# A change to a kernel

A Trainium2 kernel in raw Bass. Each change is traced through the code before it is run; then its result is given, and at the end why.

## The inputs

From the reference program:

~~~python
kernel_name = 'mk_macaron_d2_jaxref_r8_792da3'
~~~

The reference program's inputs, by name, type and shape:

~~~text
L0_attn_x: float32 [1, 2048, 128]
L0_attn_wq: float32 [128, 128]
L0_attn_wk: float32 [128, 128]
L0_attn_wv: float32 [128, 128]
L0_attn_wo: float32 [128, 128]
L0_attn_bo: float32 [128]
L0_ffn_Wr: float32 [8, 128]
L0_ffn_W1: float32 [8, 128, 512]
L0_ffn_b1: float32 [8, 512]
L0_ffn_Wo: float32 [512, 128]
L0_ffn_bo: float32 [128]
L0_ffn_gamma: float32 [128]
L0_ffn_beta: float32 [128]
L1_attn_W: float32 [384, 128]
L1_attn_b: float32 [384]
L1_ffn_W1: float32 [512, 128]
L1_ffn_b1: float32 [512]
L1_ffn_W2: float32 [128, 512]
L1_ffn_b2: float32 [128]
~~~

## The kernel

This version passes the check below. Parts that the changes do not touch are left out, as marked.

~~~python
from contextlib import ExitStack
import concourse.bass as bass
from concourse import mybir
F32 = mybir.dt.float32
BF16 = mybir.dt.bfloat16
F16 = mybir.dt.float16
I32 = mybir.dt.int32
ALU = mybir.AluOpType
ACT = mybir.ActivationFunctionType
AX = mybir.AxisListType
P = 128
T = 2048
D = 128
NB = T // P
CH = 512
NCH = T // CH
BPC = CH // P
H = 16
DH = D // H
G = 4
NG = H // G
SCALE = float(DH) ** -0.5
E = 8
HID = 512
HT = HID // P
# ... lines 26 to 31 stand in the diff
COLS = P // SLOT
MAX_ROW = TERMS * DH
MAX_PARTS = 2
MAX_UNIT = 16384.0
VW = 32
# ... lines 37 to 39 left out
    def on(self, engine):
        self.engine = engine
        return self
# ... lines 43 to 46 left out
    def wait(self):
        if self.count:
            self.engine.wait_ge(self.semaphore, self.count)
def macaron_layers(nc, x_in, wq, wk, wv, wo, bo, wr, w1, b1, wo2, bo2, gamma, beta,
# ... lines 51 to 54 left out
    def sb(name, shape, dt=F32):
        if name not in buffers:
            buffers[name] = stack.enter_context(nc.sbuf_tensor(name, shape, dt))
        return buffers[name]
    def sem(name):
        names[0] += 1
        return stack.enter_context(nc.semaphore(f"{name}_{names[0]}"))
    with stack:
        blk = stack.enter_context(nc.Block())
        psum = stack.enter_context(nc.psum_tensor("psum", [P, 8, CH], F32))
        x_res = sb("x_res", [P, NB, D])
        ident = sb("ident", [P, P])
        ident_bf = sb("ident_bf", [P, P], BF16)
        later_keys = sb("later_keys", [P, P], BF16)
        ones_mat = sb("ones_mat", [P, P])
        xn = sb("xn", [P, NB, D])
        xn_t = sb("xn_t", [P, T])
        hidden = sb("hidden", [P, 2, HT, CH])
        parts = sb("parts", [P, 8 * 2 * CH], F16)
        x_plus = sb("x_plus", [P, NB, D])
        q_slots = sb("q_slots", [P, NG, T], F16)
        k_slots = sb("k_slots", [P, H, T], F16)
# ... lines 77 to 84 left out
        qk_bias, fb1_col = bias_cols[:, 0:2], bias_cols[:, 2:2 + HT]
        wr_t = sb("wr_t", [P, E])
# ... lines 87 to 93 stand in the diff
        beta_half = sb("beta_half", [P, D])
        rank = sb("rank", [P, E])
# ... lines 96 to 102 stand in the diff
        out_dram = out[0].rearrange("(b p) d -> p b d", p=P)
        class NormScratch:
            def __init__(self, name):
                self.stats = sb(f"{name}_stats", [P, NB, 6])
                self.mean_var = sb(f"{name}_mean_var", [P, NB, 2])
                self.v = sb(f"{name}_v", [P, NB])
                self.rstd = sb(f"{name}_rstd", [P, NB])
                self.tmp = sb(f"{name}_tmp", [P, NB])
        def norm_stats(dve, own, s, src, b0, n):
            own.wait()
            for b in range(b0, b0 + n):
                own(dve.bn_stats(s.stats[:, b, :], src[:, b, :]))
            own.wait()
            for b in range(b0, b0 + n):
                own(dve.bn_aggr(s.mean_var[:, b, :], s.stats[:, b, :]))
            own.wait()
# ... lines 119 to 133 left out
        def norm_apply(dve, s, dst, src, b):
            return dve.tensor_scalar(dst[:, b, :], src[:, b, :], s.mean_var[:, b, 0:1], s.rstd[:, b:b + 1],
                                     ALU.subtract, ALU.mult)
        def bcast_blocks(tile2d, n):
            return tile2d[:, :].rearrange("p (a d) -> p a d", a=1).broadcast_to([P, n, D])
# ... lines 139 to 147 stand in the diff
                    norm_apply(dve, scratch, xn, x_res, b).then_inc(self.ready, 1)
        class Projection:
            V_BANK = 3
            def __init__(self, w_qkv, biased, norms, order):
                self.w_qkv, self.biased, self.norms, self.order = w_qkv, biased, norms, order
                self.xnt_psum, self.xnt_ready = sem("xnt_psum"), sem("xnt_ready")
                self.proj_done, self.hi_ready, self.lo_ready = sem("proj_done"), sem("hi_ready"), sem("lo_ready")
# ... lines 155 to 164 left out
            def transposes(self, pe, n):
                self.norms.wait(pe, self.order[n])
                if n >= 2:
                    pe.wait_ge(self.xnt_ready, n)
                for i in range(BPC):
                    last = pe.transpose(self.t_bank(n)[:, i * P:(i + 1) * P], xn[:, self.order[n] * BPC + i, :], ident[:, :])
                last.then_inc(self.xnt_psum, 1)
# ... lines 172 to 219 left out
        def expert_layer(first, order, given, norms, next_norms, released=None, following=None):
            s1, s2 = NormScratch("norm"), NormScratch("norm_out")
            x_parts = parts[:, 0:4 * CH].rearrange("p (n r t) -> p n r t", n=2, r=2)
            logit = sb("logit", [P, BPC, E])
            top = sb("top", [P, BPC])
            tied = sb("tied", [P, BPC, E])
            onehot = sb("onehot", [P, NB, NPART, E], BF16)
            onehot_t = sb("onehot_t", [NPART * E, 2, CH], BF16)
# ... lines 228 to 231 left out
            MASK_BANKS, DOWN_BANK, PREP_BANK = 4, 6, 7
            xnt_psum, xhi_ready, xnt_ready = sem("xnt_psum"), sem("xhi_ready"), sem("xnt_ready")
            xlo_ready = sem("xlo_ready")
            logits_done, onehot_ready = sem("logits_done"), sem("onehot_ready")
            oht_psum, oht_ready = sem("oht_psum"), sem("oht_ready")
            mask_psum, mask_ready, xmask_ready = sem("mask_psum"), sem("mask_ready"), sem("xmask_ready")
            expert_mm, experts_done = sem("expert_mm"), sem("experts_done")
            gelu_done, down_done, y_ready = sem("gelu_done"), sem("down_done"), sem("y_ready")
            pool_pre = sem("pool_pre")
            if first:
                x_loaded = [sem(f"x_loaded{n}") for n in range(2)]
                w1_loaded = [sem(f"w1_loaded{n}") for n in range(2)]
# ... lines 244 to 251 stand in the diff
                w1_in = q_slots[:, :, :].rearrange("p a t -> p (a t)").bitcast(F32).rearrange("p (e i) -> p e i", e=E)
                taken = [0]
# ... lines 254 to 264 left out
                wmax = sb("wmax", [P, 3])
                wmax_col = sb("wmax_col", [P, 1])
                wmax_row = sb("wmax_row", [1, 1])
# ... lines 268 to 270 left out
                qk_max = sb("qk_max", [P, 3])
                qk_max_row = sb("qk_max_row", [3, 1])
                qk_max_diag = sb("qk_max_diag", [3, 3])
# ... lines 274 to 281 stand in the diff
                    return bass.AP(tensor=ap.tensor, offset=ap.offset, ap=[[0, P], [1, ap.shape[0]]])
                @blk.sync
                def _(sp):
                    w1_dram = w1.rearrange("e d i -> d e i")
                    sp.dma_start(x_res[:, 0:BPC, :], x_dram[:, 0:BPC, :]).then_inc(x_loaded[0], 16)
                    sp.dma_start(w1_in[:, 0:E // 2, :], w1_dram[:, 0:E // 2, :]).then_inc(w1_loaded[0], 16)
# ... lines 288 to 291 left out
                    for dst, src in ((bo2_bc[:, :], row(bo2)),
# ... lines 293 to 297 left out
                                     (col_in[2:2 + HT, :], fb1.rearrange("(t p) -> t p", p=P)),
                                     (w_qkv0[:, 0, :], wq), (w_qkv0[:, 1, :], wk), (w_qkv0[:, 2, :], wv),
# ... lines 300 to 305 stand in the diff
                    sp.dma_start(slot_dram[0][:, TERMS, :, :],
                                 k_slots[:, 1, :]).then_inc(rest_rows_stored, 16)
                    sp.dma_start(slot_dram[1][:, TERMS, MAX_PARTS:DH, :],
                                 k_slots[0:H * (DH - MAX_PARTS), 1, :]).then_inc(rest_rows_stored, 16)
                    sp.dma_start(slot_dram[1][:, TERMS, 0:MAX_PARTS, :],
                                 k_slots[0:H * MAX_PARTS, 0, :]).then_inc(rest_rows_stored, 16)
                    sp.wait_ge(rest_rows_stored, 16 * 3)
                    sp.wait_ge(b1_moved, 16 * NPART)
                    sp.wait_ge(later_loaded, 16 * N_LATER)
            @blk.tensor
            def _(pe):
                def transposes(n):
                    norms.wait(pe, order[n])
                    if n >= 1:
                        pe.wait_ge(oht_ready, n)
                    for i in range(BPC):
                        last = pe.transpose(psum[:, PREP_BANK, i * P:(i + 1) * P], xn[:, order[n] * BPC + i, :], ident[:, :])
                    last.then_inc(xnt_psum, 1)
# ... lines 324 to 330 stand in the diff
                    last.then_inc(logits_done, 1)
                def choices(n):
                    pe.wait_ge(onehot_ready, n + 1)
# ... lines 334 to 361 left out
                def biases(n):
                    pe.wait_ge(oht_ready, n + 1)
# ... lines 364 to 370 stand in the diff
                    if n >= 1:
                        pe.wait_ge(y_ready, n)
# ... lines 373 to 376 left out
                    for i in range(BPC):
                        for t in range(HT):
                            last = pe.matmul(psum[:, DOWN_BANK, i * D:(i + 1) * D],
                                             hidden[:, n % 2, t, i * P:(i + 1) * P], wo2_sb[:, t, :],
                                             start=(t == 0), stop=(t == HT - 1))
                    last.then_inc(down_done, 1)
# ... lines 383 to 396 stand in the diff
                    pe.matmul(psum[:, PREP_BANK, 0:2], ones_mat[:, :], abs_sum[:, :], start=True, stop=True)
# ... lines 398 to 400 left out
                    last.then_inc(total_ready, 1)
# ... lines 402 to 413 stand in the diff
                    pe.wait_ge(oht_ready, NCH)
# ... lines 415 to 499 left out
            def _(pool):
                if first:
# ... lines 502 to 508 left out
                    pool.affine_select(out=ident_bf[:, :], in_=ident_bf[:, :], compare_op=ALU.not_equal, fill=1.0,
                                       base=0, pattern=[[-1, P]], channel_multiplier=1).then_inc(masks_done, 1)
                    pool.affine_select(out=later_keys[:, :], in_=later_keys[:, :], compare_op=ALU.is_ge, fill=NEG,
                                       base=0, pattern=[[1, P]], channel_multiplier=-1).then_inc(masks_done, 1)
                    pool.iota(rank[:, :], pattern=[[-1, E]], base=E, channel_multiplier=0,
                              allow_small_or_imprecise_dtypes=True).then_inc(masks_done, 1)
# ... lines 515 to 520 stand in the diff
                    lo, hi = order[n] * BPC, (order[n] + 1) * BPC
                    norms.wait(pool, order[n])
                    pool.tensor_tensor(x_plus[:, lo:hi, :], xn[:, lo:hi, :], bcast_blocks(bo2_bc, BPC),
                                       ALU.add).then_inc(pool_pre, 1)
                    pool.tensor_tensor(x_res[:, lo:hi, :], x_res[:, lo:hi, :], bcast_blocks(beta_half, BPC),
                                       ALU.add).then_inc(pool_pre, 1)
            @blk.vector
            def _(dve):
# ... lines 529 to 538 left out
                    def per_block(ap):
                        return ap.rearrange("p (b a) -> p b a", a=1).broadcast_to([P, BPC, E])
# ... lines 541 to 577 left out
                def scale_of_w1():
                    own(dve.memset(wmax[:, :], 0.0))
                    own.wait()
                    for half in range(2):
                        dve.wait_ge(w1_loaded[half], 16)
                        own(dve.tensor_reduce(wmax[:, half:half + 1], w1_in[:, half * E // 2:(half + 1) * E // 2, :],
                                              axis=AX.XY, op=ALU.max, apply_absolute_value=True))
# ... lines 585 to 598 stand in the diff
                                          ALU.arith_shift_right))
                    own.wait()
# ... lines 601 to 653 left out
                def qk_scales(part):
                    if part == 0:
                        own(dve.memset(qk_max[:, :], 0.0))
                        own.wait()
                        own(dve.tensor_reduce(qk_max[:, 0:1], w_qkv0[:, 0:2, :], axis=AX.XY, op=ALU.max,
                                              apply_absolute_value=True))
# ... lines 660 to 674 stand in the diff
                        own(dve.tensor_tensor(qk_scale[:, 1:2], qk_scale[:, 1:2], psum[:, PREP_BANK, P + 2:P + 3],
                                              ALU.max))
# ... lines 677 to 701 left out
                for k in range(NCH * E):
# ... lines 703 to 734 left out
                        qk_scales(0)
                    if first and n == 3 and e in (2, 4):
# ... lines 737 to 742 stand in the diff
            x_parts = parts[:, 0:4 * CH].rearrange("p (n r t) -> p n r t", n=2, r=2)
            up_done, relu_done, down_done = sem("up_done"), sem("relu_done"), sem("down_done")
            pool_pre, x_ready, stored = sem("pool_pre"), sem("x_ready"), sem("stored")
# ... lines 746 to 754 left out
                def down(n):
                    if n >= 2:
                        pe.wait_ge(x_ready, n - 1)
                    pe.wait_ge(relu_done, HT * (n + 1))
                    for i in range(BPC):
                        for t in range(HT):
                            last = pe.matmul(psum[:, 6 + n % 2, i * D:(i + 1) * D],
                                             hidden[:, n % 2, t, i * P:(i + 1) * P], tw2_t[:, t, :],
                                             start=(t == 0), stop=(t == HT - 1))
                    last.then_inc(down_done, 1)
# ... lines 765 to 806 left out
            def _(pool):
                for n in range(NCH):
                    lo, hi = order[n] * BPC, (order[n] + 1) * BPC
                    norms.wait(pool, order[n])
                    pool.tensor_tensor(x_plus[:, lo:hi, :], x_res[:, lo:hi, :], bcast_blocks(fb2_half, BPC),
                                       ALU.add).then_inc(pool_pre, 1)
# ... lines 813 to 815 left out
                def low_part(n):
                    dve.wait_ge(hi_ready, n + 1)
                    dve.scalar_tensor_tensor(out=x_parts[:, n % 2, 1, :], in0=psum[:, 4 + n % 2, :], scalar=X_SCALE,
                                             in1=x_parts[:, n % 2, 0, :], op0=ALU.mult,
                                             op1=ALU.subtract).then_inc(lo_ready, 1)
# ... lines 821 to 842 left out
            def _(sp):
                if last_layer:
                    for n in range(NCH):
                        lo, hi = order[n] * BPC, (order[n] + 1) * BPC
                        sp.wait_ge(x_ready, n + 1)
                        sp.dma_start(out_dram[:, lo:hi, :], x_res[:, lo:hi, :]).then_inc(stored, 16)
                    sp.wait_ge(stored, 16 * NCH)
# ... lines 850 to 900 left out
        def attention_layer(proj, layer, projected, given, next_norms, next_given, released):
# ... lines 902 to 1182 left out
            def _(pool):
                for n in range(1, NCH):
                    pool.wait_ge(parts_stored[n % 2], 16 * 2 * TERMS * (n // 2 + 1))
                    for h in range(G):
                        load_k_rows(pool, proj.order[n], h).then_inc(k_landed[proj.order[n] - 1], 16)
            @blk.sync
            def _(sp):
# ... lines 1190 to 1215 left out
                for i in range(4):
                    sp.wait_ge(negmax_landed[i], 16 * MAX_PARTS * len(STEPS[i::4]))
            return ring_read, len(ring_no)
# ... lines 1219 to 1230 stand in the diff
        'L0_ffn_b1', 'L0_ffn_Wo', 'L0_ffn_bo', 'L0_ffn_gamma', 'L0_ffn_beta', 'L1_attn_W', 'L1_attn_b', 'L1_ffn_W1',
        'L1_ffn_b1', 'L1_ffn_W2', 'L1_ffn_b2']
# ... lines 1233 to 1248 left out
~~~

## The check

Each version is built for the chip and then run in the instruction-level simulator with its race detector on. The run must end, and the outputs must be finite and agree with the reference within bounds. A version can fail by a data race, a semaphore race, a deadlock, NaN or inf, wrong values, a read of memory that it has not written, or a refusal by the build. The simulator fills memory that was never written with NaN and refuses most reads of bytes that still belong to an earlier tile. The race detector takes semaphore waits and drains, with what follows from them, as order. Queue order serves between TensorE's matmuls and transposes, except in the row-tile case below; on another engine it does not order a compute instruction's write after an earlier compute instruction's read, whatever the distance. It also counts as data races, when nothing orders them, two engines on one PSUM bank and 32-partition quadrant, reads included; two matmuls from different row tiles of one tiling mode into one bank and quadrant; and two Pool instructions in which different Q7 cores both read or both write the same 16 partitions, the cores being counted from each operand's start partition. A wait on an engine's compute instruction covers its earlier compute instructions. Most reads of SBUF or PSUM bytes last written under another tensor's name are refused, padding included.

## Change 1, to the kernel above

~~~diff
--- before.py
+++ after.py
@@ -26,6 +26,9 @@
 X_SCALE = 4096.0
 NEG = -1.0e30
 NPART = 3
+TILES = 24
+TGROUPS = TILES // BPC
+assert TILES >= NB + E - 1
 TERMS = 3
 Q_PARTS, K_PARTS = (0, 1, 0), (0, 0, 1)
 SLOT = 32
@@ -87,7 +90,7 @@
         w1_parts = sb("w1_parts", [P, E, 2, HID], F16)
         w1_scale = sb("w1_scale", [P, 1])
         unscale = sb("unscale", [P, 1])
-        b1_parts = sb("b1_parts", [NPART * E, HID], BF16)
+        b1_parts = sb("b1_parts", [P, HID], BF16)
         wo2_sb = sb("wo2_sb", [P, HT, D])
         bo2_bc = sb("bo2_bc", [P, D])
         gamma_half = sb("gamma_half", [P, D])
@@ -96,7 +99,15 @@
         tw1_t = sb("tw1_t", [P, HT, P], F16)
         tw2_t = sb("tw2_t", [P, HT, D])
         fb2_half = sb("fb2_half", [P, D])
+        ones_bf = sb("ones_bf", [P, P], BF16)
+        earlier = sb("earlier", [P, P], BF16)
+        region_rows = sb("region_rows", [P, E], BF16)
+        tile_rank = sb("tile_rank", [P, TILES])
+        expert_no = sb("expert_no", [P, 1])
+        expert_rows = sb("expert_rows", [E, NPART * E])
+        tile_experts = sb("tile_experts", [P, TILES], BF16)
         dve_chain = Chain(sem("dve_own"))
+        sorting_set = sem("sorting_set")
         qk_scaled = sem("qk_scaled")
         slot_dram = [nc.dram_tensor(f"{n}_rows", [H, TERMS + 1, DH, T], F16, kind="Internal").ap() for n in ("q", "k")]
         x_dram = x_in[0].rearrange("(b p) d -> p b d", p=P)
@@ -139,9 +150,12 @@
         class Norms:
             def __init__(self, name, order):
                 self.ready, self.order = sem(name), order
+                self.arrived = None
             def wait(self, engine, chunk):
                 engine.wait_ge(self.ready, BPC * (self.order.index(chunk) + 1))
             def make(self, dve, own, scratch, chunk):
+                if self.arrived:
+                    dve.wait_ge(self.arrived[chunk], 16 * BPC)
                 norm_stats(dve, own, scratch, x_res, chunk * BPC, BPC)
                 norm_rstd(dve, own, scratch, 1e-5, chunk * BPC, BPC)
                 for b in range(chunk * BPC, (chunk + 1) * BPC):
@@ -244,8 +258,8 @@
                 router_loaded, later_loaded = sem("router_loaded"), sem("later_loaded")
                 N_LATER = 16
                 masks_zeroed, masks_done, slots_set = sem("masks_zeroed"), sem("masks_done"), sem("slots_set")
-                wmax_ready, wmax_turned, wmax_one, wmax_all = sem("wmax_ready"), sem("wmax_turned"), sem("wmax_one"), sem("wmax_all")
-                wr_turned, wr_ready, w1_split = sem("wr_turned"), sem("wr_ready"), sem("w1_split")
+                weights_on_pe, weights_on_dve = sem("weights_on_pe"), sem("weights_on_dve")
+                w1_split = sem("w1_split")
                 b1_split_ready, b1_moved = sem("b1_split_ready"), sem("b1_moved")
                 sums_ready, total_ready, tern_ready, tern_turned, tern_copied = (
                     sem("sums_ready"), sem("total_ready"), sem("tern_ready"), sem("tern_turned"), sem("tern_copied"))
@@ -274,8 +288,7 @@
                 qk_scale = sb("qk_scale", [P, 2])
                 qk_exponent = sb("qk_exponent", [P, 2])
                 qk_unscale = sb("qk_unscale", [P, 2])
-                qk_max_ready, qk_max_turned, qk_diag_ready, qk_max_all = (
-                    sem("qk_max_ready"), sem("qk_max_turned"), sem("qk_diag_ready"), sem("qk_max_all"))
+                qk_on_pe, qk_on_dve = sem("qk_on_pe"), sem("qk_on_dve")
                 rest_rows_stored = sem("rest_rows_stored")
             if first:
                 def row(ap):
@@ -300,6 +313,7 @@
                                      (wo_sb[:, :], wo), (bo_bc[:, :], row(bo)), (bv_bc[:, :], row(ab[2 * D:3 * D]))):
                         sp.dma_start(dst, src).then_inc(later_loaded, 16)
                     sp.wait_ge(b1_split_ready, 1)
+                    sp.wait_ge(sorting_set, 2)
                     for r in range(NPART):
                         sp.dma_start(b1_parts[r * E:(r + 1) * E, :], b1_split[:, r, :]).then_inc(b1_moved, 16)
                     sp.wait_ge(slots_set, 2)
@@ -324,7 +338,7 @@
                 def logits(n):
                     pe.wait_ge(xnt_ready, n + 1)
                     if first and n == 0:
-                        pe.wait_ge(wr_ready, 1)
+                        pe.wait_ge(weights_on_dve, 2)
                     for i in range(BPC):
                         last = pe.matmul(psum[:, PREP_BANK, i * E:(i + 1) * E], xn_t[:, n * CH + i * P:n * CH + (i + 1) * P],
                                          wr_t[:, :], start=True, stop=True)
@@ -364,7 +378,7 @@
                     if first and n == 0:
                         pe.wait_ge(b1_moved, 16 * NPART)
                     for t in range(HT):
-                        pe.matmul(psum[:, t, :], b1_parts[:, t * P:(t + 1) * P], onehot_t[:, n % 2, :],
+                        pe.matmul(psum[:, t, :], b1_parts[0:NPART * E, t * P:(t + 1) * P], onehot_t[:, n % 2, :],
                                   start=False, stop=True).then_inc(experts_done, 1)
                 def down(n):
                     pe.wait_ge(gelu_done, HT * (n + 1))
@@ -383,14 +397,14 @@
                 def weights_max():
                     pe.wait_ge(masks_done, 5)
                     pe.wait_ge(router_loaded, 32)
-                    pe.transpose(psum[:, 1, 0:E], wr_in, ident[0:E, 0:E]).then_inc(wr_turned, 1)
+                    pe.transpose(psum[:, 1, 0:E], wr_in, ident[0:E, 0:E]).then_inc(weights_on_pe, 1)
                     transposes(0)
-                    pe.wait_ge(wmax_ready, 1)
-                    pe.transpose(psum[0:1, 0, 0:P], wmax_col[:, :], ident[:, :]).then_inc(wmax_turned, 1)
+                    pe.wait_ge(weights_on_dve, 1)
+                    pe.transpose(psum[0:1, 0, 0:P], wmax_col[:, :], ident[:, :]).then_inc(weights_on_pe, 1)
                     logits(0)
-                    pe.wait_ge(wmax_one, 1)
+                    pe.wait_ge(weights_on_dve, 3)
                     pe.matmul(psum[:, 0, P:P + 1], ones_mat[0:1, :], wmax_row[:, :], start=True,
-                              stop=True).then_inc(wmax_all, 1)
+                              stop=True).then_inc(weights_on_pe, 1)
                 def other_weights_a():
                     pe.wait_ge(oht_ready, 3)
                     pe.wait_ge(sums_ready, 2)
@@ -402,12 +416,12 @@
                 def qk_scales(part):
                     if part == 0:
                         pe.wait_ge(tern_copied, 1)
-                        pe.wait_ge(qk_max_ready, 1)
-                        pe.transpose(psum[0:3, PREP_BANK, 0:P], qk_max[:, :], ident[:, :]).then_inc(qk_max_turned, 1)
+                        pe.wait_ge(qk_on_dve, 1)
+                        pe.transpose(psum[0:3, PREP_BANK, 0:P], qk_max[:, :], ident[:, :]).then_inc(qk_on_pe, 1)
                     else:
-                        pe.wait_ge(qk_diag_ready, 1)
+                        pe.wait_ge(qk_on_dve, 2)
                         pe.matmul(psum[:, PREP_BANK, P:P + 3], ones_mat[0:3, :], qk_max_diag[:, :], start=True,
-                                  stop=True).then_inc(qk_max_all, 1)
+                                  stop=True).then_inc(qk_on_pe, 1)
                 def other_weights_b():
                     pe.wait_ge(tern_ready, 2)
                     pe.wait_ge(y_ready, 2)
@@ -515,6 +529,23 @@
                     pool.memset(k_slots[:, :, :].rearrange("p h t -> p (h t)").bitcast(I32), 0).then_inc(slots_set, 1)
                     pool.wait_ge(slots_set, 1)
                     pool.memset(k_slots[0:H * MAX_PARTS, 0, :], MAX_UNIT).then_inc(slots_set, 1)
+                    pool.memset(b1_parts[:, :], 0.0).then_inc(sorting_set, 1)
+                    pool.memset(tile_experts[:, :], 0.0).then_inc(sorting_set, 1)
+                    pool.memset(ones_bf[:, :], 1.0).then_inc(sorting_set, 1)
+                    pool.memset(earlier[:, :], 1.0).then_inc(sorting_set, 1)
+                    pool.memset(region_rows[:, :], 0.0).then_inc(sorting_set, 1)
+                    pool.iota(tile_rank[:, :], pattern=[[1, TILES]], base=0, channel_multiplier=0,
+                              allow_small_or_imprecise_dtypes=True).then_inc(sorting_set, 1)
+                    pool.iota(expert_no[:, :], pattern=[[0, 1]], base=0, channel_multiplier=1,
+                              allow_small_or_imprecise_dtypes=True).then_inc(sorting_set, 1)
+                    pool.wait_ge(masks_done, 5)
+                    for r in range(NPART):
+                        pool.tensor_copy(expert_rows[:, r * E:(r + 1) * E], ident[0:E, 0:E]).then_inc(sorting_set, 1)
+                    pool.wait_ge(sorting_set, 7 + NPART)
+                    pool.affine_select(out=earlier[:, :], in_=earlier[:, :], compare_op=ALU.is_gt, fill=0.0,
+                                       base=0, pattern=[[1, P]], channel_multiplier=-1).then_inc(sorting_set, 1)
+                    pool.iota(region_rows[0:1, :], pattern=[[T, E]], base=0, channel_multiplier=0,
+                              allow_small_or_imprecise_dtypes=True).then_inc(sorting_set, 1)
                     pool.wait_ge(later_loaded, 16 * N_LATER)
                     pool.wait_ge(sums_ready, 2)
                 for n in range(NCH):
@@ -585,14 +616,14 @@
                     dve.wait_ge(router_loaded, 32)
                     own(dve.tensor_reduce(wmax[0:E, 2:3], b1_in, axis=AX.X, op=ALU.max, apply_absolute_value=True))
                     own.wait()
-                    dve.tensor_reduce(wmax_col[:, :], wmax[:, :], axis=AX.X, op=ALU.max).then_inc(wmax_ready, 1)
-                    dve.wait_ge(wr_turned, 1)
-                    dve.tensor_copy(wr_t[:, :], psum[:, 1, 0:E]).then_inc(wr_ready, 1)
-                    dve.wait_ge(wmax_turned, 1)
-                    dve.tensor_reduce(wmax_row[:, :], psum[0:1, 0, 0:P], axis=AX.X, op=ALU.max).then_inc(wmax_one, 1)
+                    dve.tensor_reduce(wmax_col[:, :], wmax[:, :], axis=AX.X, op=ALU.max).then_inc(weights_on_dve, 1)
+                    dve.wait_ge(weights_on_pe, 1)
+                    dve.tensor_copy(wr_t[:, :], psum[:, 1, 0:E]).then_inc(weights_on_dve, 1)
+                    dve.wait_ge(weights_on_pe, 2)
+                    dve.tensor_reduce(wmax_row[:, :], psum[0:1, 0, 0:P], axis=AX.X, op=ALU.max).then_inc(weights_on_dve, 1)
                     rest_of_x(0)
                     choose(0)
-                    dve.wait_ge(wmax_all, 1)
+                    dve.wait_ge(weights_on_pe, 3)
                     own(dve.tensor_scalar(wmax_col[:, :], psum[:, 0, P:P + 1], 2.0 ** -100, None, ALU.max))
                     own.wait()
                     own(dve.tensor_scalar(exponent[:, :].bitcast(I32), wmax_col[:, :].bitcast(I32), 23, None,
@@ -660,15 +691,15 @@
                         own(dve.tensor_reduce(qk_max[:, 1:2], w_qkv1[:, 0:2, :], axis=AX.XY, op=ALU.max,
                                               apply_absolute_value=True))
                         dve.tensor_reduce(qk_max[:, 2:3], bias_cols[:, 0:2], axis=AX.X, op=ALU.max,
-                                          apply_absolute_value=True).then_inc(qk_max_ready, 1)
+                                          apply_absolute_value=True).then_inc(qk_on_dve, 1)
                     elif part == 1:
-                        dve.wait_ge(qk_max_turned, 1)
+                        dve.wait_ge(qk_on_pe, 1)
                         own(dve.tensor_reduce(qk_max_row[:, :], psum[0:3, PREP_BANK, 0:P], axis=AX.X, op=ALU.max))
                         own.wait()
                         dve.tensor_scalar(qk_max_diag[:, :], ident[0:3, 0:3], qk_max_row[:, 0:1], None,
-                                          ALU.mult).then_inc(qk_diag_ready, 1)
+                                          ALU.mult).then_inc(qk_on_dve, 1)
                     else:
-                        dve.wait_ge(qk_max_all, 1)
+                        dve.wait_ge(qk_on_pe, 2)
                         own(dve.tensor_scalar(qk_scale[:, :], psum[:, PREP_BANK, P:P + 2], float(D), 2.0 ** -30,
                                               ALU.mult, ALU.max))
                         own.wait()
@@ -737,6 +768,339 @@
                         qk_scales(e // 2)
                 finish(NCH - 1)
             return y_ready, NCH
+        region_dram = nc.dram_tensor("expert_regions", [E * T, D], F32, kind="Internal").ap()
+        sorted_dram = nc.dram_tensor("sorted_rows", [TILES * P, D], F32, kind="Internal").ap()
+        def sorted_expert_layer(order, given, norms, next_norms, next_given, released):
+            s1, s2 = NormScratch("norm"), NormScratch("norm_out")
+            x_parts = parts[:, 0:4 * CH].rearrange("p (n r t) -> p n r t", n=2, r=2)
+            x_sorted = q_slots[:, :, :].rearrange("p g t -> p (g t)").bitcast(F32)[:, 0:TILES * D].rearrange(
+                "p (k d) -> p k d", d=D)
+            logit = sb("logit", [P, BPC, E])
+            top = sb("top", [P, BPC])
+            tied = sb("tied", [P, BPC, E])
+            onehot = sb("onehot", [P, NB, NPART, E], BF16)
+            before = sb("before", [P, E], BF16)
+            chunk_sum = sb("chunk_sum", [P, E])
+            place_f = sb("place_f", [P, NB])
+            place = sb("place", [P, NB], I32)
+            back_e = sb("back_e", [P, NB, E])
+            back_f = sb("back_f", [P, NB])
+            back = sb("back", [P, NB], I32)
+            tiles_i = sb("tiles_i", [E, 2], I32)
+            tiles_bf = sb("tiles_bf", [E, 1], BF16)
+            first_tile = sb("first_tile", [E, 2])
+            tile_shift = sb("tile_shift", [E, 1])
+            shift_diag = sb("shift_diag", [E, E])
+            from_first = sb("from_first", [E, TILES])
+            tile_choice = sb("tile_choice", [E, TILES])
+            tile_f = sb("tile_f", [1, TILES])
+            tile_i = sb("tile_i", [1, 2, TILES], I32)
+            T_BANKS, DOWN_BANK, LOGIT_BANK, RANK_BANK = 4, 6, 7, 6
+            xnt_psum, xnt_ready, logits_done = sem("xnt_psum"), sem("xnt_ready"), sem("logits_done")
+            onehot_ready, ranked, placed, counted = sem("onehot_ready"), sem("ranked"), sem("placed"), sem("counted")
+            table_psum, table_step, table_ready, back_ready = (
+                sem("table_psum"), sem("table_step"), sem("table_ready"), sem("back_ready"))
+            scattered = sem("scattered")
+            group_moved = [sem(f"group_moved{n}") for n in range(TGROUPS)]
+            LANDED, STORED = 16 * BPC, 16 * BPC + 16
+            sorted_psum, hi_ready, lo_ready = sem("sorted_psum"), sem("hi_ready"), sem("lo_ready")
+            experts_done, gelu_done, down_done = sem("experts_done"), sem("gelu_done"), sem("down_done")
+            joined, y_ready, y_normed, y_scaled = sem("joined"), sem("y_ready"), sem("y_normed"), sem("y_scaled")
+            arrived = [sem(f"rows_arrived{c}") for c in range(NCH)]
+            beta_added = sem("beta_added")
+            next_norms.arrived = arrived
+            def slots_of_group(n):
+                return (n % NCH) * BPC, (n % NCH + 1) * BPC
+            count_psum, first_psum, back_psum = psum[0:E, 0, 0:1], psum[0:E, 1, 0:1], psum[:, 7, 0:E]
+            expert_psum, shift_psum = psum[0:1, 2, 0:TILES], psum[0:1, 2, TILES:2 * TILES]
+            choice_psum = psum[0:NPART * E, 2, 2 * TILES:3 * TILES]
+            @blk.tensor
+            def _(pe):
+                def transposes(n):
+                    norms.wait(pe, order[n])
+                    if n >= 2:
+                        pe.wait_ge(xnt_ready, n - 1)
+                    for i in range(BPC):
+                        last = pe.transpose(psum[:, T_BANKS + n % 2, i * P:(i + 1) * P], xn[:, order[n] * BPC + i, :],
+                                            ident[:, :])
+                    last.then_inc(xnt_psum, 1)
+                def logits(n):
+                    pe.wait_ge(xnt_ready, n + 1)
+                    for i in range(BPC):
+                        last = pe.matmul(psum[:, LOGIT_BANK, i * E:(i + 1) * E],
+                                         xn_t[:, n * CH + i * P:n * CH + (i + 1) * P], wr_t[:, :], start=True, stop=True)
+                    last.then_inc(logits_done, 1)
+                def ranks(n):
+                    pe.wait_ge(onehot_ready, n + 1)
+                    if n == 0:
+                        pe.wait_ge(sorting_set, 9 + NPART)
+                    for i in range(BPC):
+                        out_i = psum[:, RANK_BANK, i * E:(i + 1) * E]
+                        pe.matmul(out_i, ones_bf[:, :], region_rows[:, :], start=True, stop=False)
+                        if n:
+                            pe.matmul(out_i, ones_bf[:, :], before[:, :], start=False, stop=False)
+                        for j in range(i):
+                            pe.matmul(out_i, ones_bf[:, :], onehot[:, n * BPC + j, 0, :], start=False, stop=False)
+                        last = pe.matmul(out_i, earlier[:, :], onehot[:, n * BPC + i, 0, :], start=False, stop=True)
+                    last.then_inc(ranked, 1)
+                def tile_table():
+                    pe.wait_ge(counted, 1)
+                    pe.matmul(count_psum, before[:, :], ones_bf[:, 0:1], start=True, stop=True).then_inc(table_psum, 1)
+                    pe.wait_ge(table_step, 1)
+                    pe.matmul(first_psum, earlier[0:E, 0:E], tiles_bf[:, :], start=True,
+                              stop=True).then_inc(table_psum, 1)
+                    pe.wait_ge(table_step, 2)
+                    pe.matmul(expert_psum, expert_no[0:E, :], tile_choice[:, :], start=True, stop=True)
+                    pe.matmul(shift_psum, tile_shift[:, :], tile_choice[:, :], start=True, stop=True)
+                    pe.matmul(choice_psum, expert_rows[:, :], tile_choice[:, :], start=True,
+                              stop=True).then_inc(table_psum, 1)
+                    pe.wait_ge(table_step, 3)
+                    pe.matmul(back_psum, ones_mat[0:E, :], shift_diag[:, :], start=True, stop=True).then_inc(table_psum, 1)
+                def sorted_transposes(n):
+                    pe.wait_ge(group_moved[n], LANDED)
+                    if n < 2:
+                        pe.wait_ge(xnt_ready, NCH)
+                    else:
+                        pe.wait_ge(lo_ready, n - 1)
+                    for i in range(BPC):
+                        last = pe.transpose(psum[:, T_BANKS + n % 2, i * P:(i + 1) * P], x_sorted[:, n * BPC + i, :],
+                                            ident[:, :])
+                    last.then_inc(sorted_psum, 1)
+                def experts(n):
+                    if n == 0:
+                        pe.wait_ge(table_ready, 2)
+                    chosen = [pe.value_load(tile_i[0:1, 0, n * BPC + i:n * BPC + i + 1], min_val=0, max_val=E - 1)
+                              for i in range(BPC)]
+                    pe.wait_ge(lo_ready, n + 1)
+                    for t in range(HT):
+                        if n >= 1:
+                            pe.wait_ge(gelu_done, HT * (n - 1) + t + 1)
+                        pe.matmul(psum[:, t, :], b1_parts[:, t * P:(t + 1) * P],
+                                  tile_experts[:, n * BPC:(n + 1) * BPC].rearrange("p (k a) -> p k a", a=1).broadcast_to(
+                                      [P, BPC, P]), start=True, stop=False)
+                        for i in range(BPC):
+                            for wp, xp in ((0, 0), (0, 1), (1, 0)):
+                                weights = w1_parts[:, bass.ds(chosen[i], 1), wp, t * P:(t + 1) * P]
+                                last = pe.matmul(psum[:, t, i * P:(i + 1) * P], weights.rearrange("p a i -> p (a i)"),
+                                                 x_parts[:, n % 2, xp, i * P:(i + 1) * P], start=False,
+                                                 stop=(i, wp) == (BPC - 1, 1))
+                        last.then_inc(experts_done, 1)
+                def down(n):
+                    pe.wait_ge(gelu_done, HT * (n + 1))
+                    if n >= 1:
+                        pe.wait_ge(y_ready, n)
+                    for i in range(BPC):
+                        for t in range(HT):
+                            last = pe.matmul(psum[:, DOWN_BANK, i * D:(i + 1) * D],
+                                             hidden[:, n % 2, t, i * P:(i + 1) * P], wo2_sb[:, t, :],
+                                             start=(t == 0), stop=(t == HT - 1))
+                    last.then_inc(down_done, 1)
+                pe.wait_ge(*released)
+                transposes(0)
+                logits(0)
+                for n in range(NCH):
+                    if n + 1 < NCH:
+                        transposes(n + 1)
+                    ranks(n)
+                    if n + 1 < NCH:
+                        logits(n + 1)
+                tile_table()
+                sorted_transposes(0)
+                for n in range(TGROUPS):
+                    experts(n)
+                    if n + 1 < TGROUPS:
+                        sorted_transposes(n + 1)
+                    if n >= 1:
+                        down(n - 1)
+                down(TGROUPS - 1)
+            @blk.scalar
+            def _(act):
+                def high_part(n):
+                    act.wait_ge(sorted_psum, n + 1)
+                    if n >= 2:
+                        act.wait_ge(experts_done, HT * (n - 1))
+                    act.activation(x_parts[:, n % 2, 0, :], psum[:, T_BANKS + n % 2, :], ACT.Copy,
+                                   scale=X_SCALE).then_inc(hi_ready, 1)
+                for n in range(NCH):
+                    act.wait_ge(xnt_psum, n + 1)
+                    act.copy(xn_t[:, n * CH:(n + 1) * CH], psum[:, T_BANKS + n % 2, :]).then_inc(xnt_ready, 1)
+                high_part(0)
+                for n in range(TGROUPS):
+                    for t in range(HT):
+                        act.wait_ge(experts_done, n * HT + t + 1)
+                        if n >= 2:
+                            act.wait_ge(down_done, n - 1)
+                        act.activation(hidden[:, n % 2, t, :], psum[:, t, :], ACT.Gelu,
+                                       scale=unscale[:, 0:1]).then_inc(gelu_done, 1)
+                        if t == 0 and n + 1 < TGROUPS:
+                            high_part(n + 1)
+            @blk.gpsimd
+            def _(pool):
+                def join(n):
+                    lo, hi = slots_of_group(n)
+                    pool.wait_ge(group_moved[n], LANDED)
+                    if n >= NCH:
+                        pool.wait_ge(y_normed, n - NCH + 1)
+                    pool.tensor_tensor(x_plus[:, lo:hi, :], x_sorted[:, n * BPC:(n + 1) * BPC, :], bcast_blocks(bo2_bc, BPC),
+                                       ALU.add).then_inc(joined, 1)
+                def scale(n):
+                    lo, hi = slots_of_group(n)
+                    pool.wait_ge(y_normed, n + 1)
+                    pool.tensor_tensor(xn[:, lo:hi, :], xn[:, lo:hi, :], bcast_blocks(gamma_half, BPC),
+                                       ALU.mult).then_inc(y_scaled, 1)
+                for n in range(NCH):
+                    lo, hi = order[n] * BPC, (order[n] + 1) * BPC
+                    norms.wait(pool, order[n])
+                    pool.tensor_tensor(x_res[:, lo:hi, :], x_res[:, lo:hi, :], bcast_blocks(beta_half, BPC),
+                                       ALU.add).then_inc(beta_added, 1)
+                    pool.wait_ge(placed, n + 1)
+                    for i in range(BPC):
+                        b = n * BPC + i
+                        pool.indirect_dma_start(out=region_dram, out_offset=bass.IndirectOffsetOnAxis(place[:, b:b + 1], 0),
+                                                in_=xn[:, lo + i, :], in_offset=None).then_inc(scattered, 16)
+                join(0)
+                join(1)
+                for n in range(TGROUPS):
+                    scale(n)
+                    if n + 2 < TGROUPS:
+                        join(n + 2)
+                pool.wait_ge(back_ready, 1)
+                pool.wait_ge(beta_added, NCH)
+                for n in range(TGROUPS):
+                    pool.wait_ge(group_moved[n], STORED)
+                for c in next_norms.order:
+                    for i in range(BPC):
+                        b = order.index(c) * BPC + i
+                        pool.indirect_dma_start(out=x_res[:, c * BPC + i, :], out_offset=None, in_=sorted_dram,
+                                                in_offset=bass.IndirectOffsetOnAxis(back[:, b:b + 1], 0),
+                                                compute_op=ALU.add).then_inc(arrived[c], 16)
+            @blk.vector
+            def _(dve):
+                own = dve_chain.on(dve)
+                def choose(n):
+                    def per_block(ap):
+                        return ap.rearrange("p (b a) -> p b a", a=1).broadcast_to([P, BPC, E])
+                    dve.wait_ge(logits_done, n + 1)
+                    own(dve.tensor_copy(logit[:, :, :], psum[:, LOGIT_BANK, 0:BPC * E].rearrange(
+                        "p (b e) -> p b e", e=E)))
+                    own.wait()
+                    own(dve.tensor_reduce(top[:, :], logit[:, :, :], axis=AX.X, op=ALU.max))
+                    own.wait()
+                    own(dve.tensor_tensor(tied[:, :, :], logit[:, :, :], per_block(top[:, :]), ALU.is_ge))
+                    own.wait()
+                    rank_b = rank[:, :].rearrange("p (a e) -> p a e", a=1).broadcast_to([P, BPC, E])
+                    own(dve.tensor_tensor(tied[:, :, :], tied[:, :, :], rank_b, ALU.mult))
+                    own.wait()
+                    own(dve.tensor_reduce(top[:, :], tied[:, :, :], axis=AX.X, op=ALU.max))
+                    own.wait()
+                    own(dve.tensor_tensor(onehot[:, n * BPC:(n + 1) * BPC, 0, :], tied[:, :, :], per_block(top[:, :]),
+                                          ALU.is_equal))
+                    own.wait()
+                    dve.sem_inc(onehot_ready, 1)
+                def take_places(n):
+                    blocks = slice(n * BPC, (n + 1) * BPC)
+                    dve.wait_ge(ranked, n + 1)
+                    own(dve.tensor_tensor(tied[:, :, :], psum[:, RANK_BANK, 0:BPC * E].rearrange(
+                        "p (b e) -> p b e", e=E), onehot[:, blocks, 0, :], ALU.mult))
+                    own.wait()
+                    own(dve.tensor_reduce(place_f[:, blocks], tied[:, :, :], axis=AX.X, op=ALU.add))
+                    own.wait()
+                    dve.tensor_copy(place[:, blocks], place_f[:, blocks]).then_inc(placed, 1)
+                    own(dve.tensor_reduce(chunk_sum[:, :], onehot[:, blocks, 0, :].rearrange("p b e -> p e b"), axis=AX.X,
+                                          op=ALU.add))
+                    own.wait()
+                    if n == 0:
+                        own(dve.tensor_copy(before[:, :], chunk_sum[:, :]))
+                    else:
+                        own(dve.tensor_tensor(before[:, :], before[:, :], chunk_sum[:, :], ALU.add))
+                    own.wait()
+                def tile_table():
+                    dve.sem_inc(counted, 1)
+                    dve.wait_ge(table_psum, 1)
+                    own(dve.tensor_scalar(tiles_i[:, 0:1], count_psum, float(P - 1), None, ALU.add))
+                    own.wait()
+                    own(dve.tensor_scalar(tiles_i[:, 1:2], tiles_i[:, 0:1], 7, None, ALU.arith_shift_right))
+                    own.wait()
+                    dve.tensor_copy(tiles_bf[:, :], tiles_i[:, 1:2]).then_inc(table_step, 1)
+                    dve.wait_ge(table_psum, 2)
+                    own(dve.tensor_copy(first_tile[:, 0:1], first_psum))
+                    own.wait()
+                    own(dve.tensor_tensor(first_tile[:, 1:2], first_tile[:, 0:1], tiles_i[:, 1:2], ALU.add))
+                    own(dve.scalar_tensor_tensor(out=tile_shift[:, :], in0=expert_no[0:E, :], scalar=float(NB),
+                                                 in1=first_tile[:, 0:1], op0=ALU.mult, op1=ALU.subtract))
+                    own(dve.tensor_scalar(from_first[:, :], tile_rank[0:E, :], first_tile[:, 0:1], None, ALU.is_ge))
+                    own.wait()
+                    dve.scalar_tensor_tensor(out=tile_choice[:, :], in0=tile_rank[0:E, :], scalar=first_tile[:, 1:2],
+                                             in1=from_first[:, :], op0=ALU.is_lt, op1=ALU.mult).then_inc(table_step, 1)
+                    dve.tensor_scalar(shift_diag[:, :], ident[0:E, 0:E], tile_shift[:, 0:1], float(-P), ALU.mult,
+                                      ALU.mult).then_inc(table_step, 1)
+                    dve.wait_ge(table_psum, 3)
+                    own(dve.tensor_tensor(tile_f[:, :], shift_psum, tile_rank[0:1, :], ALU.add))
+                    own.wait()
+                    dve.tensor_scalar(tile_i[:, 1, :], tile_f[:, :], float(P), None, ALU.mult).then_inc(table_ready, 1)
+                    own(dve.tensor_copy(tile_i[:, 0, :], expert_psum))
+                    own.wait()
+                    dve.tensor_copy(tile_experts[0:NPART * E, :], choice_psum).then_inc(table_ready, 1)
+                def ways_back():
+                    dve.wait_ge(table_psum, 4)
+                    own(dve.tensor_tensor(back_e[:, :, :], onehot[:, :, 0, :],
+                                          back_psum.rearrange("p (a e) -> p a e", a=1).broadcast_to([P, NB, E]), ALU.mult))
+                    own.wait()
+                    own(dve.tensor_reduce(back_f[:, :], back_e[:, :, :], axis=AX.X, op=ALU.add))
+                    own.wait()
+                    dve.tensor_tensor(back[:, :], back_f[:, :], place_f[:, :], ALU.add).then_inc(back_ready, 1)
+                def low_part(n):
+                    dve.wait_ge(hi_ready, n + 1)
+                    dve.scalar_tensor_tensor(out=x_parts[:, n % 2, 1, :], in0=psum[:, T_BANKS + n % 2, :], scalar=X_SCALE,
+                                             in1=x_parts[:, n % 2, 0, :], op0=ALU.mult,
+                                             op1=ALU.subtract).then_inc(lo_ready, 1)
+                def finish(n):
+                    lo, hi = slots_of_group(n)
+                    dve.wait_ge(down_done, n + 1)
+                    dve.wait_ge(joined, n + 1)
+                    dve.tensor_tensor(x_plus[:, lo:hi, :], psum[:, DOWN_BANK, :].rearrange("p (b d) -> p b d", d=D),
+                                      x_plus[:, lo:hi, :], ALU.add).then_inc(y_ready, 1)
+                    dve.wait_ge(y_ready, n + 1)
+                    norm_stats(dve, own, s2, x_plus, lo, BPC)
+                    norm_rstd(dve, own, s2, 1e-12, lo, BPC)
+                    if n == 0:
+                        dve.wait_ge(scattered, 16 * NB)
+                    if n >= NCH:
+                        dve.wait_ge(group_moved[n - NCH], STORED)
+                    for b in range(lo, hi):
+                        last = norm_apply(dve, s2, xn, x_plus, b)
+                        if b < hi - 1:
+                            own(last)
+                    last.then_inc(y_normed, 1)
+                if given < 1:
+                    norms.make(dve, own, s1, order[0])
+                for n in range(NCH):
+                    choose(n)
+                    if given <= n + 1 < NCH:
+                        norms.make(dve, own, s1, order[n + 1])
+                    take_places(n)
+                tile_table()
+                ways_back()
+                low_part(0)
+                for n in range(TGROUPS):
+                    if n + 1 < TGROUPS:
+                        low_part(n + 1)
+                    finish(n)
+                for c in next_norms.order[:next_given]:
+                    next_norms.make(dve, own, s1, c)
+            @blk.sync
+            def _(sp):
+                sp.wait_ge(table_ready, 1)
+                sp.wait_ge(scattered, 16 * NB)
+                for k in range(TILES):
+                    start = sp.value_load(tile_i[0:1, 1, k:k + 1], min_val=0, max_val=E * T - P)
+                    sp.dma_start(x_sorted[:, k, :], region_dram[bass.ds(start, P), :]).then_inc(group_moved[k // BPC], 16)
+                for n in range(TGROUPS):
+                    lo, hi = slots_of_group(n)
+                    sp.wait_ge(y_scaled, n + 1)
+                    sp.dma_start(sorted_dram[n * CH:(n + 1) * CH, :].rearrange("(k p) d -> p k d", p=P),
+                                 xn[:, lo:hi, :]).then_inc(group_moved[n], 16)
+            return y_ready, TGROUPS
         def ternary_layer(last_layer, order, given, norms, next_norms, released, following=None):
             s1 = NormScratch("norm")
             xnt_psum, hi_ready, lo_ready = sem("xnt_psum"), sem("hi_ready"), sem("lo_ready")
@@ -1219,12 +1583,12 @@
         UP, DOWN = (0, 1, 2, 3), (3, 2, 1, 0)
         BETWEEN, TURNING = (3, 2, 0, 1), (0, 3, 1, 2)
         orders = (UP, UP, BETWEEN, TURNING, TURNING, DOWN)
-        norms = [Norms(f"xn_ready{i}", order) for i, order in enumerate((UP, UP, BETWEEN, BETWEEN, TURNING, DOWN))]
+        norms = [Norms(f"xn_ready{i}", order) for i, order in enumerate((UP, UP, BETWEEN, TURNING, TURNING, DOWN))]
         projections = {1: Projection(w_qkv0, False, norms[1], orders[1]), 4: Projection(w_qkv1, True, norms[4], orders[4])}
         released = expert_layer(True, orders[0], 0, norms[0], norms[1], following=projections[1])
         released = attention_layer(projections[1], 0, True, 3, norms[2], 2, released)
-        released = expert_layer(False, orders[2], 2, norms[2], norms[3], released)
-        released = ternary_layer(False, orders[3], 3, norms[3], norms[4], released, projections[4])
+        released = sorted_expert_layer(orders[2], 2, norms[2], norms[3], 1, released)
+        released = ternary_layer(False, orders[3], 1, norms[3], norms[4], released, projections[4])
         released = attention_layer(projections[4], 1, False, 3, norms[5], 2, released)
         ternary_layer(True, orders[5], 2, norms[5], None, released)
 _INS = ['L0_attn_x', 'L0_attn_wq', 'L0_attn_wk', 'L0_attn_wv', 'L0_attn_wo', 'L0_attn_bo', 'L0_ffn_Wr', 'L0_ffn_W1',
~~~

### Trace

1. Hunks in order.
   - Constants: TILES=24, TGROUPS=6, and an assert 24 >= 16+7.
   - `b1_parts` grows to 128 partitions, and sorting constants and `sorting_set` are added.
   - `Norms.arrived` adds a wait in `make`.
   - The semaphores `wmax_*` and `wr_*` merge into `weights_on_pe/dve`, and `qk_max_*` into `qk_on_pe/dve`.
   - SP gains a wait on `sorting_set` 2.
   - PE biases slice `b1_parts[0:24]`.
   - Pool gains memsets, iotas, copies and an affine_select.
   - The new `sorted_expert_layer` uses banks 0-7, `q_slots` as `x_sorted`, `region_dram` and `sorted_dram`.
   - norms[3] takes order TURNING, with next_given 1.

2. Merged weight semaphores. PE increments `weights_on_pe` at the router transpose (1), the wmax transpose (2) and the ones matmul (3). DVE increments `weights_on_dve` at `wmax_col` (1), `wr_t` (2) and `wmax_row` (3). PE waits 1, then 2 inside `logits(0)`, then 3. DVE waits 1, 2, 3. Each semaphore has one incrementing engine and each threshold names one increment. The qk pair runs 1, 1, 2, 2 in the same way. No race and no cycle.

3. `sorting_set`. The increments are five memsets (5), two iotas (7), three copies (10), affine (11) and iota (12). Pool waits for 10 before rewriting `earlier` and `region_rows`, and PE waits for 9+3=12. SP waits for 2, which covers the `b1_parts` memset before its DMA writes rows 0-23. All Pool operands start at partition 0, so core numbering agrees. `region_rows` holds multiples of 2048 up to 14336, exact in BF16.

4. Are ranks right? `earlier[p,j]` is 1 for j-p>0, so the matmul gives the number of earlier tokens in the block. Row 0 of `region_rows` adds e*2048, `before` adds earlier chunks (per-partition counts at most 12 when used here, exact), and the j loop adds earlier blocks. `place` becomes e*2048+rank. For n=0, `before` is skipped. For n=3, `take_places(2)` has updated it and finished `own.wait()` before `choose(3)` raises `onehot_ready` to 4. The index b=n*4+i pairs with `xn[:, lo + i, :]`, lo=order[n]*4. Correct.

5. Tile table. tiles = (count+127)>>7, and first_tile is the strict prefix. tile_shift = 16e-first. A chosen tile k starts at (k+16e-first)*128 in `region_dram`. `back` = place - 128*(16e-first) = first*128+rank, matching row k*128+p of `sorted_dram`. A tile beyond the used count has an all-zero choice, so it starts at k*128, at most 2944, within max 16256. `table_step` 1, 2, 3 and `table_psum` 1 to 4 alternate without a cycle. SP needs `table_ready` 1 for `tile_i[1]`. PE needs 2, which follows the copy of `tile_i[0]`.

6. PSUM. Rank bank 6: ranks(n) waits for `onehot_ready` n+1, issued after the DVE read in `take_places(n-1)`. Logit bank 7: logits(n+1) follows that same wait. `back_psum` in bank 7 is written after `counted`, and no later matmul of this layer uses bank 7, because DOWN_BANK is 6. Banks 0-2 of the table are re-used by experts(0) after `table_ready` 2. T banks: sorted_transposes(0) and (1) wait for `xnt_ready` 4; (2) waits for `lo_ready` 1, (5) for `lo_ready` 4, each covering the last reader of the same bank.

7. Expert accumulation. Each bank t opens with a 512-column bias matmul with start=True, then twelve start=False matmuls on 128-column parts. The Trainium skill's PSUM page states that a start clears the bank's bits and that later writes add where bits are set, so the columns accumulate. `b1_parts` and `tile_experts` are zero in rows 24-127. At n=1, t=0 PE waits for `gelu_done` 1; at n=5, t=3, for 20. Both name the earlier Gelu on that bank.

8. Engine cycle? ACT after Gelu (n, 0) waits for `sorted_psum` n+2. PE supplies it after the remaining experts(n), needing Gelus of n-1 and `lo_ready` n, already issued, and SP's loads, which wait for no Gelu. Pool order is join0, join1, scale0, join2, scale1, join3, scale2, join4, and join4 needs `y_normed` 1. finish(4) also needs group_moved[0]=80, whose store follows scale0. No cycle.

9. Scratch reuse. `q_slots` holds 4*2048*2=16384 bytes and `x_sorted` needs 24*128*4=12288. SP writes it after `table_ready`, hence after earlier PE readers. `xn` is overwritten in finish(0) after `scattered` 256. `group_moved` has 64 from the loads, and its store needs `y_scaled`, which itself follows the 64, so no mixed count can reach 64. The accumulating gathers wait for `beta_added` 4 and all six STORED counts, and `arrived[c]` at 64 guards the next `make`.

10. Who writes every byte that `region_dram[bass.ds(start, P), :]` reads? The only writer is the indirect scatter: 16 DMAs of 128 rows, 2048 rows out of 16384. The loads read 24*128=3072 rows. Could overlap explain that difference? Used tiles of different experts are disjoint. An expert with count c supplies c rows from e*2048 and its last tile reads on to the next multiple of 128. With c=200, rows 200-255 of its region are read unwritten. Unused tile 23 reads rows 2944-3071, rank 896 on of expert 1, likewise normally unwritten. No printed line clears `region_dram`, an Internal tensor created in this change; omitted lines sit in older parts that predate the name.

11. Do those rows stay harmless? Never-written memory holds NaN under the check. By arithmetic, tokens are separate columns in the up matmuls and separate output rows in `down`, and `back` names only real rows, so a strict data-moving transpose would keep the NaN confined. Yet the NaN reaches computing instructions: `pe.transpose(... x_sorted ...)`, the ACT copy with X_SCALE, `low_part`, Gelu, and Pool's `join`. If the transpose is evaluated as in.T @ identity, as the Trainium skill's TensorE page writes its result, 0*NaN also spoils all 128 tokens of the tile. Either way NaN appears on the way, which the check counts.

12. Operands. The register-selected stationary slice of `w1_parts` and 24 `value_load`s on both PE and SP are unusual, but no printed rule refuses them. New SBUF growth is a few KiB and the total cannot be formed.

13. Weighing. Synchronisation, ranks and indices close. The remaining fault is independent of schedule: partly filled tiles load unwritten rows of `region_dram`, so NaN enters the transposes, Gelu and the join. The forecast is NaN on the way, with some chance that it stays confined and is tolerated, and a smaller one that the load itself is reported as an unwritten read.

Verdict before the run: it produces NaN or inf (chance of passing: 30 in 100).

### Result

The version produced NaN or inf.

~~~text
NonfiniteError: expert_regions has 3328 nan elements, 20.3125%
~~~

## Trying a fix

Step 10 found it. `expert_regions` is `region_dram`; 20.3125% makes the read 16384 elements, one 128-row load into `x_sorted`, and its 3328 NaN elements are 26 rows that no scatter wrote. All rows need finite bytes before the scatters; `k_slots[:, 1, :]` already holds zeros.

~~~diff
--- before.py
+++ after.py
@@ -324,5 +324,12 @@
                     sp.dma_start(slot_dram[1][:, TERMS, 0:MAX_PARTS, :],
                                  k_slots[0:H * MAX_PARTS, 0, :]).then_inc(rest_rows_stored, 16)
-                    sp.wait_ge(rest_rows_stored, 16 * 3)
+                    zero_rows = k_slots[:, :, :].rearrange("p h t -> p (h t)").bitcast(F32)[:, T // 2:T].rearrange(
+                        "p (k d) -> p k d", d=D)
+                    cleared = P * (T // 2 // D)
+                    n_clears = E * T // cleared
+                    for r in range(n_clears):
+                        sp.dma_start(region_dram[r * cleared:(r + 1) * cleared, :].rearrange("(p k) d -> p k d", p=P),
+                                     zero_rows).then_inc(rest_rows_stored, 16)
+                    sp.wait_ge(rest_rows_stored, 16 * (3 + n_clears))
                     sp.wait_ge(b1_moved, 16 * NPART)
                     sp.wait_ge(later_loaded, 16 * N_LATER)
~~~

Sixteen stores of 1024 zero rows cover all 16384 rows, and SP waits for count 304 before its attention work, which the scatters likely follow through the stored parts and the norms. No semaphore or SBUF is added. The risks are a missing order in left-out attention lines, and a second fault in the sorted layer, whose later instructions have not yet run: dynamic weights, the accumulating gathers or value bounds. Chance of passing: 66 in 100.

The patched version passed the check.

The run confirms that zeros in `region_dram` before the scatters remove the NaN, and that the sorted layer's later instructions pass too; the patched version was not run on a chip. It cures the fault, at the price of sixteen stores over all 16384 rows, on whose completion SP waits. The forecast's order from that wait to the scatters guessed at left-out attention lines. `sorted_dram` needs no such fill, since its six stores write all 3072 rows.

## Why change 1 failed

The deciding rule is in the check: memory that was never written holds NaN, and here the run stopped at the DMA that read it. A load of whole 128-row tiles therefore needs its padding rows written as well as its data rows. Before the change, no printed line used this buffer: the older layer did not sort tokens into padded tiles.

On a chip, finite stale rows would do no harm, since every token keeps its own column or row and `back` names only scattered rows. If stale DRAM decoded as NaN or inf, the result would depend on whether the fp32 PE transpose spreads it, which was not run and stays open here.

The trace in hindsight. Step 10 decided it, by comparing 2048 scattered rows with 3072 loaded ones and giving the partly filled tile as the example. One claim proves false for this run: step 11, and with it the forecast in step 13, has the NaN reach the transposes, Gelu and the join, but the run stopped at the load. Its spreading through the transpose was conditional and stays unsettled. The doubt in step 13 whether confined NaN would be tolerated is settled: it is not. The recounts hold: `sorting_set` reaches 12, `group_moved` 64 and then 80, `gelu_done` 1 and 20, `q_slots` 16384 bytes against 12288, and tile 23 starts at 2944. The patched version's pass supports the closings on semaphores, banks and `value_load` operands in the simulator. The trace named no second fault, and no run showed one.

To carry over. When a change scatters rows into a fresh DRAM buffer and then loads fixed-size tiles from it, count the rows written against the rows loaded, padding included, and find the line that initialises the difference before the first load.
